# A change to a kernel

A Trainium2 kernel in Tile. Each change is traced through the code before it is run; then its result is given, and at the end why.

## The inputs

The reference program's inputs, by name, type and shape:

~~~text
x: float32 [128, 32, 512]
itok_B_78_3631: int32 [128]
L0_cond_log_dt: float32 [32]
L0_cond_C: float32 [32, 64, 2]
L0_cond_log_A_real: float32 [32, 64]
L0_cond_A_imag: float32 [32, 64]
L0_cond_D: float32 [32]
L0_ffn_gate_w: float32 [16, 512]
L0_ffn_bias: float32 [16]
L0_ffn_Wg: float32 [16, 256, 512]
L0_ffn_Wu: float32 [16, 256, 512]
L0_ffn_Wd: float32 [16, 512, 256]
L0_ffn_Sg: float32 [256, 512]
L0_ffn_Su: float32 [256, 512]
L0_ffn_Sd: float32 [512, 256]
~~~

## The kernel

This version passes the check below.

~~~python
import math
from contextlib import ExitStack
import numpy as np
import concourse.bass as bass
import concourse.tile as tile
from concourse import mybir
from concourse.masks import make_identity
from concourse._compat import with_exitstack
F32 = mybir.dt.float32
BF16 = mybir.dt.bfloat16
F16 = mybir.dt.float16
I32 = mybir.dt.int32
AF = mybir.ActivationFunctionType
ALU = mybir.AluOpType
AX = mybir.AxisListType
PSUM = bass.MemoryType.PSUM
SYNC = mybir.DependencyInfo(mybir.DependencyClass.Sync, mybir.DependencyReason.DATA)
P = 128
B, H, L, N = 128, 32, 512, 64
E, TOPK, I = 16, 4, 256
KT = L // P
IT = I // P
HB = 4
NB = H // HB
TB = HB * P
NC2 = H * N // P
PAD = P
YW = L + E
R = 3
SPARE = 16
AHEAD = 4
NT = (B * H * TOPK - E) // P + E
WSZ = 2 * KT * I + IT * L
TWO_PI = 2.0 * math.pi
C1 = 6.28125
C2 = math.floor((TWO_PI - C1) * 2.0**20) / 2.0**20
C3 = TWO_PI - C1 - C2
LN2_1 = 45426.0 / 65536.0
LN2_2 = math.log(2.0) - LN2_1
SERIES = [1.0 / math.factorial(n) for n in range(7, 0, -1)]
LA, LB = 32, 16
ROUND = 1.5 * 2.0**23
@with_exitstack
def ssm_moe_kernel(
    ctx: ExitStack,
    tc: tile.TileContext,
    x: bass.AP,
    length: bass.AP,
    log_dt: bass.AP,
    c_ri: bass.AP,
    log_a: bass.AP,
    a_imag: bass.AP,
    d_skip: bass.AP,
    gate_w: bass.AP,
    bias: bass.AP,
    w_all: bass.AP,
    out: bass.AP,
):
    nc = tc.nc
    WD = 2 * KT * I
    const = ctx.enter_context(tc.tile_pool(name="const", bufs=1))
    big = ctx.enter_context(tc.tile_pool(name="big", bufs=1))
    xp = ctx.enter_context(tc.tile_pool(name="xp", bufs=2))
    fp = ctx.enter_context(tc.tile_pool(name="fp", bufs=2))
    sp = ctx.enter_context(tc.tile_pool(name="sp", bufs=2))
    d1 = ctx.enter_context(tc.tile_pool(name="d1", bufs=1, space=bass.MemoryType.DRAM))
    ps_m = ctx.enter_context(tc.tile_pool(name="ps_m", bufs=2, space=PSUM))
    ps_g = ctx.enter_context(tc.tile_pool(name="ps_g", bufs=2, space=PSUM))
    ps_u = ctx.enter_context(tc.tile_pool(name="ps_u", bufs=2, space=PSUM))
    ps_o = ctx.enter_context(tc.tile_pool(name="ps_o", bufs=2, space=PSUM))
    conv = ctx.enter_context(ExitStack())
    ks1 = conv.enter_context(tc.tile_pool(name="ks1", bufs=1))
    yp = conv.enter_context(tc.tile_pool(name="yp", bufs=2))
    def small(name, shape, src, dtype=F32):
        t = const.tile(shape, dtype, tag=name, name=name)
        nc.sync.dma_start(out=t, in_=src)
        return t
    logs = const.tile([P, 2, NC2], F32, tag="logs", name="logs")
    for j in range(2):
        nc.sync.dma_start(
            out=logs[j * N : (j + 1) * N, 0, :], in_=log_dt[j].partition_broadcast(N)
        )
    nc.sync.dma_start(out=logs[:, 1, :], in_=log_a)
    aim = small("aim", [P, NC2], a_imag)
    cc = small("cc", [P, 2, NC2], c_ri)
    dsk = const.tile([LA, H, LB], F32, tag="dsk", name="dsk")
    nc.gpsimd.memset(dsk, 0.0)
    nc.sync.dma_start(out=dsk[LA - 1 : LA, :, LB - 1], in_=d_skip)
    len_row_i = small("len_row_i", [P, B], length.partition_broadcast(P), I32)
    len_col_i = small("len_col_i", [P, 1], length.unsqueeze(1), I32)
    bias_b = small("bias_b", [P, E], bias.partition_broadcast(P))
    gw = small("gw", [P, KT, E], gate_w)
    yT = big.tile([P, KT, H * P], F32, tag="yT", name="yT")
    ring = big.tile([P, R, WSZ], F32, tag="ring", name="ring")
    ring_flat = ring.rearrange("p r w -> p (r w)")
    w_sh = ring[:, R - 1, :]
    y_rows = d1.tile([B * H, YW], F32, tag="y_rows", name="y_rows")
    out_bh = out[: B * H, :].rearrange("(b h) l -> b h l", h=H)
    def load_x(tb, name):
        t = xp.tile([P, HB, L], F32, tag="x", name=f"{name}{tb}")
        nc.sync.dma_start(out=t, in_=x[:, tb * HB : (tb + 1) * HB, :])
        return t
    ident = const.tile([P, P], F32, tag="ident", name="ident")
    make_identity(nc, ident)
    def iota(name, pattern, base, mult=0, shape=None):
        t = const.tile(shape or [P, pattern[0][1]], F32, tag=name, name=name)
        nc.gpsimd.iota(
            t,
            pattern,
            base=base,
            channel_multiplier=mult,
            allow_small_or_imprecise_dtypes=True,
        )
        return t
    lpos = iota("lpos", [[-1, L]], L - 1)
    cpos = iota("cpos", [[1, P]], 0)
    tpos = iota("tpos", [[1, NT]], 0)
    epos = iota("epos", [[1, E]], 0)
    ppos = iota("ppos", [[0, 1]], 0, 1)
    lab = const.tile([P, LA + LB], F32, tag="lab", name="lab")
    for part, n, step in ((lab[:, :LA], LA, LB), (lab[:, LA:], LB, 1)):
        nc.gpsimd.iota(
            part,
            [[-step, n]],
            base=step * (n - 1),
            channel_multiplier=0,
            allow_small_or_imprecise_dtypes=True,
        )
    half_pi = const.tile([P, 1], F32, tag="half_pi", name="half_pi")
    nc.gpsimd.memset(half_pi, math.pi / 2)
    ones = const.tile([P, P], BF16, tag="ones", name="ones")
    nc.gpsimd.memset(ones, 1.0)
    before = const.tile([P, E, E], BF16, tag="before", name="before")
    nc.gpsimd.memset(before, 1.0)
    nc.gpsimd.affine_select(
        out=before,
        in_=before,
        compare_op=ALU.is_gt,
        fill=0.0,
        base=0,
        pattern=[[1, E], [-1, E]],
        channel_multiplier=0,
    )
    upto = const.tile([E, E], BF16, tag="upto", name="upto")
    nc.gpsimd.memset(upto, 1.0)
    nc.gpsimd.affine_select(
        out=upto,
        in_=upto,
        compare_op=ALU.is_ge,
        fill=0.0,
        base=0,
        pattern=[[1, E]],
        channel_multiplier=-1,
    )
    less = const.tile([E, P], BF16, tag="less", name="less")
    nc.gpsimd.memset(less, -float(KT - 1))
    run_on = const.tile([P, E, H], F32, tag="run_on", name="run_on")
    nc.gpsimd.memset(run_on, 1.0)
    nc.gpsimd.memset(run_on[:, :, 0:1], 0.0)
    len_col = const.tile([P, 1], F32, tag="len_col", name="len_col")
    nc.vector.tensor_copy(len_col, len_col_i)
    key_row = const.tile([P, B], F32, tag="key_row", name="key_row")
    nc.vector.tensor_copy(key_row, len_row_i)
    key_col = const.tile([P, 1], F32, tag="key_col", name="key_col")
    for key, raw, own in ((key_row, key_row, cpos), (key_col, len_col, ppos)):
        nc.vector.tensor_scalar(key, raw, 0.0, float(L), ALU.max, ALU.min)
        nc.vector.scalar_tensor_tensor(key, key, float(P), own, ALU.mult, ALU.subtract)
    longer = const.tile([P, B], BF16, tag="longer", name="longer")
    nc.vector.tensor_scalar(longer, key_row, key_col, None, ALU.is_lt)
    reach = const.tile([P, KT], BF16, tag="reach", name="reach")
    nc.vector.memset(reach, 1.0)
    for n in range(1, KT):
        nc.vector.tensor_scalar(
            reach[:, n : n + 1], len_col, float(n * P), None, ALU.is_gt
        )
    def ptile(name):
        return const.tile([P, NC2], F32, tag=name, name=name)
    def reduce_angle(r, k):
        nc.vector.tensor_scalar(k, r, 1.0 / TWO_PI, ROUND, ALU.mult, ALU.add)
        nc.vector.tensor_scalar(k, k, ROUND, None, ALU.subtract)
        for part in (C1, C2, C3):
            nc.vector.scalar_tensor_tensor(r, k, -part, r, ALU.mult, ALU.add)
        nc.vector.tensor_scalar(r, r, -math.pi, math.pi, ALU.max, ALU.min)
    def exp_parts(v, q, k, s):
        nc.vector.tensor_scalar(v, v, -87.0, 88.0, ALU.max, ALU.min)
        nc.vector.tensor_scalar(k, v, 1.0 / math.log(2.0), ROUND, ALU.mult, ALU.add)
        nc.vector.tensor_scalar(k, k, ROUND, None, ALU.subtract)
        for part in (LN2_1, LN2_2):
            nc.vector.scalar_tensor_tensor(v, k, -part, v, ALU.mult, ALU.add)
        nc.vector.tensor_scalar(q, v, SERIES[0], None, ALU.mult)
        for c in SERIES[1:]:
            nc.vector.scalar_tensor_tensor(q, q, c, v, ALU.add, ALU.mult)
        nc.vector.tensor_scalar(s, k, 127.0, 2.0**23, ALU.add, ALU.mult)
    def exp_into(dst, v, name):
        shape = list(v.shape)
        k, q = (ks1.tile(shape, F32, tag=f"exp_{t}", name=f"{name}_{t}") for t in "kq")
        s = ks1.tile(shape, I32, tag="exp_s", name=f"{name}_s")
        exp_parts(v, q, k, s)
        nc.vector.scalar_tensor_tensor(dst, q, 1.0, s.bitcast(F32), ALU.add, ALU.mult)
    NX = LA + LB
    CHUNKS = ((0, 2), (2, 4), (6, 4), (10, 6))
    NMAX = max(n for _, n in CHUNKS)
    WMAX = NMAX * NX
    def wide(name, w, dtype=F32, most=WMAX):
        return ks1.tile([P, most], dtype, tag=name, name=f"{name}{w}")[:, :w]
    dn = const.tile([P, 2, NC2], F32, tag="dn", name="dn")
    exp_into(dn.rearrange("p a c -> p (a c)"), logs.rearrange("p a c -> p (a c)"), "dn")
    dt, nar = dn[:, 0, :], dn[:, 1, :]
    dta_r, dta_i = ptile("dta_r"), ptile("dta_i")
    nc.vector.scalar_tensor_tensor(dta_r, nar, -1.0, dt, ALU.mult, ALU.mult)
    nc.vector.tensor_mul(dta_i, aim, dt)
    f_r = ks1.tile([P, NC2, 2, LB], F32, tag="f_r", name="f_r")
    f_i = ks1.tile([P, NC2, 2, LB], F32, tag="f_i", name="f_i")
    nc.gpsimd.memset(f_r, 0.0)
    nc.gpsimd.memset(f_i, 0.0)
    zero = const.tile([2 * NMAX, PAD], F32, tag="zero", name="zero")
    nc.gpsimd.memset(zero, 0.0)
    def waves(c0, n, lead):
        w = lead + n * NX
        v, r, k, q = (wide(t, w) for t in ("wv", "wr", "wk", "wq"))
        s, mag = wide("ws", w, I32), wide("wm", w)
        def pairs(t):
            return t[:, lead:].rearrange("p (c x) -> p c x", x=NX)
        by_l = lab.unsqueeze(1).to_broadcast([P, n, NX])
        nc.vector.tensor_mul(
            pairs(r), by_l, dta_i[:, c0 : c0 + n].unsqueeze(2).to_broadcast([P, n, NX])
        )
        nc.gpsimd.tensor_mul(
            pairs(v), by_l, dta_r[:, c0 : c0 + n].unsqueeze(2).to_broadcast([P, n, NX])
        )
        if lead:
            nc.vector.tensor_copy(r[:, :lead], dta_i)
            nc.vector.tensor_copy(v[:, :lead], dta_r)
        reduce_angle(r, k)
        nc.vector.scalar_tensor_tensor(k, r, -1.0, r, ALU.mult, ALU.max)
        nc.scalar.activation(k, k, AF.Sin, bias=half_pi, scale=-1.0)
        half = None
        if lead:
            half = ptile("half")
            nc.scalar.activation(half, r[:, :lead], AF.Sin, scale=0.5)
        nc.scalar.activation(r, r, AF.Sin)
        exp_parts(v, q, wide("we", w), s)
        s = s.bitcast(F32)
        nc.vector.scalar_tensor_tensor(mag, q, 1.0, s, ALU.add, ALU.mult)
        return tuple(pairs(t) for t in (mag, k, r)), (mag, q, s, r, half)
    first, (mag, q, s, r, half) = waves(*CHUNKS[0], NC2)
    t0, t1, t2, t3 = (ptile(f"t{i}") for i in range(4))
    ex, em1, er, ei = mag[:, :NC2], ptile("em1"), ptile("er"), ptile("ei")
    nc.vector.tensor_mul(t1, q[:, :NC2], s[:, :NC2])
    nc.vector.scalar_tensor_tensor(em1, s[:, :NC2], -1.0, t1, ALU.add, ALU.add)
    nc.vector.tensor_mul(t0, half, half)
    nc.vector.scalar_tensor_tensor(t0, t0, -2.0, ex, ALU.mult, ALU.mult)
    nc.vector.tensor_add(er, t0, em1)
    nc.vector.tensor_mul(ei, ex, r[:, :NC2])
    c_r, c_i = cc[:, 0, :], cc[:, 1, :]
    nr, ni = ptile("nr"), ptile("ni")
    nc.vector.tensor_mul(t0, c_r, er)
    nc.vector.tensor_mul(t1, c_i, ei)
    nc.vector.tensor_sub(nr, t0, t1)
    nc.vector.tensor_mul(t0, c_r, ei)
    nc.vector.tensor_mul(t1, c_i, er)
    nc.vector.tensor_add(ni, t0, t1)
    rd, m0, m1 = ptile("rd"), ptile("m0"), ptile("m1")
    nc.gpsimd.tensor_mul(m0, nar, nar)
    nc.gpsimd.tensor_mul(m1, aim, aim)
    nc.gpsimd.tensor_add(m0, m0, m1)
    nc.vector.reciprocal(rd, m0)
    nc.vector.tensor_mul(t0, ni, aim)
    nc.vector.tensor_mul(t1, nr, nar)
    nc.vector.tensor_sub(t0, t0, t1)
    nc.vector.tensor_mul(t2, ni, nar)
    nc.vector.tensor_mul(t3, nr, aim)
    nc.vector.tensor_add(t2, t2, t3)
    ct_r, ct_i = ptile("ct_r"), ptile("ct_i")
    nc.vector.scalar_tensor_tensor(ct_r, t0, 2.0, rd, ALU.mult, ALU.mult)
    nc.vector.scalar_tensor_tensor(ct_i, t2, 2.0, rd, ALU.mult, ALU.mult)
    kd_of, strip = {}, {}
    def kernels(c0, n, mag, cos, sin):
        cs = slice(c0, c0 + n)
        for j in range(2):
            rows = slice(j * N, (j + 1) * N)
            nc.vector.tensor_mul(f_r[rows, cs, j, :], cos[rows, :, LA:], mag[rows, :, LA:])
            nc.gpsimd.tensor_mul(f_i[rows, cs, j, :], sin[rows, :, LA:], mag[rows, :, LA:])
        shape = [P, n, LA]
        e_r, e_i, g_r, g_i, g_t = (
            wide(t, n * LA, most=NMAX * LA).rearrange("p (c a) -> p c a", a=LA)
            for t in ("ge_r", "ge_i", "gg_r", "gg_i", "gg_t")
        )
        nc.vector.tensor_mul(e_r, cos[:, :, :LA], mag[:, :, :LA])
        nc.gpsimd.tensor_mul(e_i, sin[:, :, :LA], mag[:, :, :LA])
        by_r = ct_r[:, cs].unsqueeze(2).to_broadcast(shape)
        by_i = ct_i[:, cs].unsqueeze(2).to_broadcast(shape)
        nc.vector.tensor_mul(g_r, e_r, by_r)
        nc.gpsimd.tensor_mul(g_t, e_i, by_i)
        nc.vector.tensor_add(g_r, g_r, g_t)
        nc.vector.tensor_mul(g_i, e_r, by_i)
        nc.gpsimd.tensor_mul(e_i, e_i, by_r)
        nc.vector.tensor_sub(g_i, g_i, e_i)
        pk = ps_o.tile([P, n, 2 * LB], F32, tag="o", name=f"pk{c0}")
        for c in range(n):
            for g, f in ((g_r, f_r), (g_i, f_i)):
                nc.tensor.matmul(
                    pk[:LA, c, :],
                    lhsT=g[:, c, :],
                    rhs=f[:, c0 + c, :, :].rearrange("p j b -> p (j b)"),
                    start=(f is f_r),
                    stop=(f is f_i),
                )
        krow = ks1.tile([LA, 2 * NMAX, LB], F32, tag="krow", name=f"krow{c0}")[:, : 2 * n, :]
        nc.vector.tensor_add(
            krow,
            pk[:LA, :, :].rearrange("a c (j b) -> a (c j) b", j=2),
            dsk[:, 2 * c0 : 2 * (c0 + n), :],
        )
        kd = d1.tile([2 * n, L + PAD], F32, tag=f"kd{c0}", name=f"kd{c0}")
        nc.sync.dma_start(out=kd[:, L:], in_=zero[: 2 * n, :])
        nc.sync.dma_start(out=kd[:, :L].rearrange("h (a b) -> a h b", a=LA), in_=krow)
        for h in range(2 * c0, 2 * (c0 + n)):
            kd_of[h] = kd[h - 2 * c0 : h - 2 * c0 + 1, :]
    def kernel_strip(tb):
        s = ks1.tile([P, HB, L], F32, tag="strip", name=f"strip{tb}", bufs=2)
        each = 1 if tb == 0 else HB
        for q in range(0, HB, each):
            kd = kd_of[tb * HB + q]
            nc.sync.dma_start(
                out=s[:, q : q + each, :],
                in_=bass.AP(kd.tensor, kd.offset, [[1, P], [PAD + L, each], [1, L]]),
            )
        strip[tb] = s
    def convolve(tb, q, xb, yb):
        h = tb * HB + q
        px = ps_m.tile([P, KT, P], F32, tag="m", name=f"px{h}")
        for jt in range(KT):
            nc.tensor.transpose(px[:, jt, :], xb[:, q, jt * P : (jt + 1) * P], ident)
        xT = xp.tile([P, KT, P], F32, tag="xT", name=f"xT{h}")
        nc.scalar.copy(xT, px)
        py = ps_g.tile([P, L], F32, tag="g", name=f"py{h}")
        for jt in range(KT):
            nc.tensor.matmul(
                py[:, : L - jt * P],
                lhsT=xT[:, jt, :],
                rhs=strip[tb][:, q, jt * P :],
                start=(jt == 0),
                stop=(jt == KT - 1),
            )
        nc.vector.scalar_tensor_tensor(
            yb[:, q, :L], lpos, len_col, py, ALU.is_lt, ALU.mult
        )
        pt = ps_u.tile([P, KT, P], F32, tag="u", name=f"pt{h}")
        for kt in range(KT):
            nc.tensor.transpose(pt[:, kt, :], yb[:, q, kt * P : (kt + 1) * P], ident)
        nc.scalar.copy(yT[:, :, h * P : (h + 1) * P], pt)
    sel = const.tile([P, E, H], F32, tag="sel", name="sel")
    rank_all = const.tile([P, H, E], F32, tag="rank_all", name="rank_all")
    def route(tb, yb):
        hs = slice(tb * HB, (tb + 1) * HB)
        pg = ps_o.tile([P, 512], F32, tag="o", name=f"pg{tb}")
        for q in range(HB):
            h = tb * HB + q
            for lt in range(KT):
                nc.tensor.matmul(
                    pg[:, q * E : (q + 1) * E],
                    lhsT=yT[:, lt, h * P : (h + 1) * P],
                    rhs=gw[:, lt, :],
                    start=(lt == 0),
                    stop=(lt == KT - 1),
                )
        s = sp.tile([P, HB, E], F32, tag="s", name=f"s{tb}")
        neg = sp.tile([P, HB * E], F32, tag="neg", name=f"neg{tb}")
        nc.vector.tensor_scalar(neg, pg[:, : HB * E], -1.0, None, ALU.mult)
        s_flat = s.rearrange("p q e -> p (q e)")
        exp_into(neg, neg, f"sig{tb}")
        nc.vector.tensor_scalar(neg, neg, 1.0, None, ALU.add)
        nc.vector.reciprocal(s_flat, neg)
        nc.vector.tensor_add(s, s, bias_b.unsqueeze(1).to_broadcast([P, HB, E]))
        other = s.unsqueeze(2).to_broadcast([P, HB, E, E])
        own = s.unsqueeze(3).to_broadcast([P, HB, E, E])
        gt = ks1.tile([P, HB, E, E], BF16, tag="gt", name=f"gt{tb}")
        eq = ks1.tile([P, HB, E, E], BF16, tag="eq", name=f"eq{tb}")
        nc.vector.tensor_tensor(gt, other, own, ALU.is_gt)
        nc.vector.tensor_tensor(eq, other, own, ALU.is_equal)
        nc.vector.tensor_mul(eq, eq, before.unsqueeze(1).to_broadcast([P, HB, E, E]))
        nc.vector.tensor_add(gt, gt, eq)
        rank = rank_all[:, hs, :]
        nc.vector.tensor_reduce(rank, gt, AX.X, ALU.add)
        nc.vector.tensor_scalar(
            sel[:, :, hs].rearrange("p e q -> p q e"), rank, float(TOPK), None, ALU.is_lt
        )
        nc.vector.scalar_tensor_tensor(s, rank, float(TOPK), s, ALU.is_lt, ALU.mult)
        tot = sp.tile([P, HB], F32, tag="tot", name=f"tot{tb}")
        nc.vector.tensor_reduce(tot, s, AX.X, ALU.add)
        nc.vector.tensor_scalar(tot, tot, 1e-20, None, ALU.add)
        inv = sp.tile([P, HB], F32, tag="inv", name=f"inv{tb}")
        nc.vector.reciprocal(inv, tot)
        nc.vector.tensor_mul(
            yb[:, :, L:], s, inv.unsqueeze(2).to_broadcast([P, HB, E])
        )
        nc.sync.dma_start(
            out=y_rows.rearrange("(b h) w -> b h w", h=H)[:, hs, :], in_=yb
        )
    def shared(tb):
        ts = slice(tb * TB, (tb + 1) * TB)
        xb = load_x(tb, "xr")
        z = fp.tile([P, IT, TB], F32, tag="z", name=f"z{tb}")
        for it in range(IT):
            pg = ps_g.tile([P, TB], F32, tag="g", name=f"g{tb}_{it}")
            pu = ps_u.tile([P, TB], F32, tag="u", name=f"u{tb}_{it}")
            for ps, w0 in ((pg, 0), (pu, I)):
                for kt in range(KT):
                    c0 = kt * 2 * I + w0 + it * P
                    nc.tensor.matmul(
                        ps,
                        lhsT=w_sh[:, c0 : c0 + P],
                        rhs=yT[:, kt, ts],
                        start=(kt == 0),
                        stop=(kt == KT - 1),
                    )
            sg = fp.tile([P, TB], F32, tag="sg", name=f"sg{tb}_{it}")
            nc.scalar.activation(sg, pg, AF.Silu)
            nc.vector.tensor_mul(z[:, it, :], sg, pu)
        for q in range(HB):
            po = ps_o.tile([P, L], F32, tag="o", name=f"o{tb}_{q}")
            for it in range(IT):
                c0 = WD + it * L
                nc.tensor.matmul(
                    po,
                    lhsT=z[:, it, q * P : (q + 1) * P],
                    rhs=w_sh[:, c0 : c0 + L],
                    start=(it == 0),
                    stop=(it == IT - 1),
                )
            nc.vector.tensor_add(xb[:, q, :], po, xb[:, q, :])
        return nc.sync.dma_start(out=out_bh[:, tb * HB : (tb + 1) * HB, :], in_=xb)
    def ctile(name, shape, dtype=F32):
        return cst.tile(shape, dtype, tag=name, name=name)
    def floor_div(out_, in_, by, n):
        nc.vector.tensor_scalar(
            out_, in_, 1.0 / by, -(by - 1) / (2.0 * by), ALU.mult, ALU.add
        )
        nc.vector.tensor_scalar(out_, out_, ROUND, None, ALU.add)
        nc.vector.tensor_scalar(out_, out_, ROUND, None, ALU.subtract)
    made = {}
    def slots():
        cnt = ctile("cnt", [P, E], BF16)
        cnt_f = ctile("cnt_f", [P, E])
        nc.vector.tensor_reduce(cnt_f, sel, AX.X, ALU.add)
        nc.vector.tensor_copy(cnt, cnt_f)
        yield
        pe = ps_m.tile([E, KT], F32, tag="m", name="pe")
        nc.tensor.matmul(pe, lhsT=cnt, rhs=reach, start=True, stop=True)
        many = ctile("many", [E, KT])
        nc.vector.tensor_copy(many, pe)
        nu, nu_b = ctile("nu", [E, 2]), ctile("nu_b", [E, 2], BF16)
        ntl, used = nu[:, 0:1], nu[:, 1:2]
        nc.vector.tensor_scalar(ntl, many[:, 0:1], float(P - 1), None, ALU.add)
        floor_div(ntl, ntl, P, 1)
        nc.vector.tensor_scalar(used, ntl, 0.0, None, ALU.is_gt)
        nc.vector.tensor_copy(nu_b, nu)
        pt = ps_m.tile([E, 2], F32, tag="m", name="pt_e")
        nc.tensor.matmul(pt, lhsT=upto, rhs=nu_b, start=True, stop=True)
        ends = ctile("ends", [E, 2])
        nc.vector.tensor_copy(ends, pt)
        tend, uend = ends[:, 0:1], ends[:, 1:2]
        tstart = ctile("tstart", [E, 1])
        nc.vector.tensor_sub(tstart, tend, ntl)
        first_slot = ctile("first_slot", [E, E], BF16)
        nc.vector.tensor_scalar(
            first_slot, ident[:E, :E], tstart, float(P), ALU.mult, ALU.mult
        )
        base = ps_m.tile([P, E], F32, tag="m", name="base")
        nc.tensor.matmul(base, lhsT=longer, rhs=cnt, start=True, stop=False)
        nc.tensor.matmul(base, lhsT=ones[:E, :], rhs=first_slot, start=False, stop=True)
        pos = ctile("pos", [P, E, H])
        nc.vector.tensor_tensor_scan(
            pos.rearrange("p e h -> p (e h)"),
            run_on.rearrange("p e h -> p (e h)"),
            sel.rearrange("p e h -> p (e h)"),
            0.0,
            ALU.mult,
            ALU.add,
        )
        nc.vector.tensor_sub(pos, pos, sel)
        nc.vector.tensor_add(pos, pos, base.unsqueeze(2).to_broadcast([P, E, H]))
        slot = ctile("slot", [P, TOPK, H])
        pick = ctile("pick", [P, H, E])
        for k in range(TOPK):
            nc.vector.scalar_tensor_tensor(
                pick, rank_all, float(k), pos.rearrange("p e h -> p h e"), ALU.is_equal, ALU.mult
            )
            nc.vector.tensor_reduce(slot[:, k, :], pick, AX.X, ALU.add)
        stl, srow = ctile("stl", [P, TOPK, H]), ctile("srow", [P, TOPK, H])
        floor_div(stl, slot, P, TOPK * H)
        nc.vector.scalar_tensor_tensor(srow, stl, -float(P), slot, ALU.mult, ALU.add)
        t_e = tpos[:E, :]
        marks = ctile("marks", [E, KT + 1, NT], BF16)
        upto_n = ctile("upto_n", [E, KT - 1])
        nc.vector.tensor_scalar(
            upto_n, many[:, 1:], 1.0 / P, tstart, ALU.mult, ALU.add
        )
        nc.vector.tensor_scalar(marks[:, 0, :], t_e, tend, None, ALU.is_ge)
        nc.vector.tensor_scalar(marks[:, KT, :], t_e, tstart, None, ALU.is_lt)
        for n in range(1, KT):
            nc.vector.tensor_scalar(
                marks[:, n, :], t_e, upto_n[:, n - 1 : n], None, ALU.is_lt
            )
        used_b = ctile("used_b", [E, P], BF16)
        nc.vector.tensor_scalar(used_b, ones[:E, :], used, None, ALU.mult)
        pr = ps_m.tile([P, 3, NT], F32, tag="m", name="pr")
        nc.tensor.matmul(pr[:, 0, :], lhsT=ones[:E, :], rhs=marks[:, 0, :], start=True, stop=True)
        nc.tensor.matmul(pr[:, 1, :], lhsT=used_b, rhs=marks[:, 0, :], start=True, stop=True)
        for n in range(1, KT):
            nc.tensor.matmul(
                pr[:, 2, :], lhsT=ones[:E, :], rhs=marks[:, n, :], start=(n == 1), stop=False
            )
        nc.tensor.matmul(pr[:, 2, :], lhsT=less, rhs=marks[:, KT, :], start=False, stop=True)
        rows3 = ctile("rows3", [P, 3, NT])
        nc.scalar.copy(rows3, pr)
        num = rows3[:, 1, :]
        ntk = ctile("ntk", [P, NT], I32)
        nc.vector.tensor_scalar(ntk, rows3[:, 2, :], 1.0, None, ALU.add)
        texp = ctile("texp", [P, NT])
        nc.vector.tensor_scalar(texp, rows3[:, 0, :], float(E - 1), None, ALU.min)
        nc.vector.tensor_scalar(
            marks[:, 1, :], num[:E, :], float(R - 1), uend, ALU.add, ALU.is_ge
        )
        nc.vector.tensor_scalar(marks[:, 2, : R - 1], t_e[:, : R - 1], uend, None, ALU.is_ge)
        pl = ps_m.tile([P, 2, NT], F32, tag="m", name="pl")
        nc.tensor.matmul(pl[:, 0, :], lhsT=ones[:E, :], rhs=marks[:, 1, :], start=True, stop=True)
        nc.tensor.matmul(
            pl[:, 1, : R - 1], lhsT=ones[:E, :], rhs=marks[:, 2, : R - 1], start=True, stop=True
        )
        lexp, lexp0 = ctile("lexp", [1, NT], I32), ctile("lexp0", [1, R - 1], I32)
        nc.vector.tensor_scalar(lexp, pl[:1, 0, :], float(E - 1), None, ALU.min)
        nc.vector.tensor_scalar(lexp0, pl[:1, 1, : R - 1], float(E - 1), None, ALU.min)
        def trow(name, dtype=F32):
            return ctile(name, [1, NT], dtype)
        def mod_r(dst, src, add):
            nc.vector.tensor_scalar(
                dst, src, 1.0 / R, add / R - (R - 1) / (2.0 * R), ALU.mult, ALU.add
            )
            nc.vector.tensor_scalar(dst, dst, ROUND, None, ALU.add)
            nc.vector.tensor_scalar(dst, dst, ROUND, -float(R), ALU.subtract, ALU.mult)
            nc.vector.scalar_tensor_tensor(dst, src, float(add), dst, ALU.add, ALU.add)
        place, first = trow("place"), trow("first")
        woff, loff, load = trow("woff", I32), trow("loff", I32), trow("load", I32)
        mod_r(place, num[:1, :], 0)
        nc.vector.tensor_scalar(woff, place, float(WSZ), None, ALU.mult)
        mod_r(place, num[:1, :], R - 1)
        nc.vector.tensor_scalar(loff, place, float(WSZ), None, ALU.mult)
        nc.vector.memset(first, 1.0)
        nc.vector.tensor_tensor(first[:, 1:], num[:1, 1:], num[:1, : NT - 1], ALU.is_gt)
        nc.vector.scalar_tensor_tensor(
            load, pl[:1, 0, :], float(E), first, ALU.is_lt, ALU.mult
        )
        fresh = trow("fresh", I32)
        nc.vector.tensor_copy(fresh, first)
        made.update(
            texp=texp, woff=woff, load=load, loff=loff, lexp=lexp, lexp0=lexp0, ntk=ntk, fresh=fresh
        )
        yield
        HALF = B * H // 2
        tok = ctile("tok", [P, H])
        nc.gpsimd.iota(
            tok,
            [[1, H]],
            base=-HALF,
            channel_multiplier=H,
            allow_small_or_imprecise_dtypes=True,
        )
        nc.vector.scalar_tensor_tensor(tok, tok, 0.0, tok, ALU.is_ge, ALU.add)
        cpos_h, tpos_h = ctile("cpos_h", [P, P], F16), ctile("tpos_h", [P, NT], F16)
        nc.vector.tensor_copy(cpos_h, cpos)
        nc.vector.tensor_copy(tpos_h, tpos)
        pa = ps_m.tile([P, NT], F32, tag="m", name="pa")
        n = 0
        for h in range(H):
            for k in range(TOPK):
                rows = sp.tile([P, P], F16, tag="rows", name=f"rows{h}_{k}", bufs=4)
                cols = sp.tile([P, NT], F16, tag="cols", name=f"cols{h}_{k}", bufs=4)
                nc.vector.tensor_scalar(
                    rows, cpos_h, srow[:, k, h : h + 1], None, ALU.is_equal
                )
                nc.vector.tensor_scalar(
                    cols,
                    tpos_h,
                    stl[:, k, h : h + 1],
                    tok[:, h : h + 1],
                    ALU.is_equal,
                    ALU.mult,
                )
                nc.tensor.matmul(
                    pa, lhsT=rows, rhs=cols, start=(n == 0), stop=(n == H * TOPK - 1)
                )
                n += 1
                if n % 22 == 0:
                    yield
        empty, row, late = ctile("empty", [P, NT]), ctile("row", [P, NT]), ctile("late", [P, NT])
        get, put = ctile("get", [P, NT], I32), ctile("put", [P, NT], I32)
        nc.vector.tensor_scalar(empty, pa, 0.0, None, ALU.is_equal)
        nc.vector.tensor_scalar(late, pa, 0.0, None, ALU.is_gt)
        nc.vector.scalar_tensor_tensor(row, pa, float(HALF), late, ALU.add, ALU.subtract)
        nc.vector.tensor_copy(get, row)
        spare = ctile("spare", [P, SPARE, SPARE])
        nc.gpsimd.iota(
            spare,
            [[0, SPARE], [P, SPARE]],
            base=B * H - HALF,
            channel_multiplier=1,
            allow_small_or_imprecise_dtypes=True,
        )
        nc.vector.tensor_mul(empty, empty, spare.rearrange("p a b -> p (a b)")[:, :NT])
        nc.vector.tensor_add(put, empty, row)
        made.update(get=get, put=put)
    kernels(*CHUNKS[0], *first)
    kernel_strip(0)
    xb = load_x(0, "x")
    nc.sync.dma_start(out=w_sh, in_=w_all[E])
    later = list(CHUNKS[1:])
    for tb in range(NB):
        yb = yp.tile([P, HB, YW], F32, tag="yb", name=f"yb{tb}")
        x_next = load_x(tb + 1, "x") if tb + 1 < NB else None
        for q in range(HB):
            convolve(tb, q, xb, yb)
        if later:
            c0, n = later.pop(0)
            kernels(c0, n, *waves(c0, n, 0)[0])
        if tb + 1 < NB:
            kernel_strip(tb + 1)
        route(tb, yb)
        xb = x_next
    conv.close()
    cst = ctx.enter_context(tc.tile_pool(name="cst", bufs=1))
    gp = ctx.enter_context(tc.tile_pool(name="gp", bufs=2))
    inits, making = [], slots()
    for tb in range(NB):
        inits.append(shared(tb))
        next(making, None)
    for _ in making:
        pass
    get, put, texp, woff, load, loff, lexp, lexp0, ntk, fresh = (
        made[t]
        for t in "get put texp woff load loff lexp lexp0 ntk fresh".split()
    )
    def dep(of, on, why):
        tc.add_manual_dep(of.ins, on.ins.name, SYNC, reason=why)
    def load_expert(e, dst, cond=None):
        return nc.sync.dma_start(
            out=dst, in_=w_all[bass.ds(e, 1)].rearrange("o p w -> p (o w)"), cond=cond
        )
    loads = []
    yg, yt, wts, zs, w0s, k_ts = {}, {}, {}, {}, {}, {}
    adds, marks = inits, {}
    def gather(t):
        yg[t] = gp.tile([P, YW], F32, tag="yg", name=f"yg{t}", bufs=AHEAD + 2)
        nc.gpsimd.indirect_dma_start(
            out=yg[t],
            out_offset=None,
            in_=y_rows[:, :],
            in_offset=bass.IndirectOffsetOnAxis(ap=get[:, t : t + 1], axis=0),
        )
    def tokens(t):
        pt = ps_m.tile([P, KT, P], F32, tag="m", name=f"gt{t}")
        for kt in range(KT):
            nc.tensor.transpose(pt[:, kt, :], yg[t][:, kt * P : (kt + 1) * P], ident)
        yt[t] = gp.tile([P, KT, P], F32, tag="yt", name=f"yt{t}")
        nc.scalar.copy(yt[t], pt)
        wts[t] = gp.tile([P, 1], F32, tag="wt", name=f"wt{t}")
        junk = gp.tile([P, E], F32, tag="junk", name=f"junk{t}")
        nc.vector.scalar_tensor_tensor(
            junk, epos, texp[:, t : t + 1], yg[t][:, L:], ALU.is_equal, ALU.mult, accum_out=wts[t]
        )
    def in_ring(t, mm):
        for other in loads[t + 1 :]:
            tc.declare_no_dep(mm.ins, other.ins, reason="another place of the ring")
        dep(mm, loads[t], "the tile's expert")
    def registers(t):
        w0s[t] = nc.tensor.value_load(
            woff[0:1, t : t + 1], min_val=0, max_val=(R - 1) * WSZ
        )
        k_ts[t] = nc.tensor.value_load(ntk[0:1, t : t + 1], min_val=1, max_val=KT)
    def inner(t):
        pgu = ps_g.tile([P, 2 * I], F32, tag="g", name=f"gu{t}")
        k_t = k_ts[t]
        def products(n):
            for q in range(KT - n, KT):
                mm = nc.tensor.matmul(
                    pgu,
                    lhsT=yt[t][:, q, :],
                    rhs=ring_flat[:, bass.ds(w0s[t] + q * 2 * I, 2 * I)],
                    start=(q == KT - n),
                    stop=(q == KT - 1),
                )
                in_ring(t, mm)
        with tc.If(k_t > 2) as many:
            with tc.If(k_t > 3) as all4:
                products(4)
            with all4.Else():
                products(3)
        with many.Else():
            with tc.If(k_t > 1) as two:
                products(2)
            with two.Else():
                products(1)
        sg = gp.tile([P, I], F32, tag="sgt", name=f"sgt{t}")
        nc.scalar.activation(sg, pgu[:, :I], AF.Silu)
        zs[t] = gp.tile([P, I], F32, tag="zt", name=f"zt{t}")
        nc.vector.scalar_tensor_tensor(zs[t], pgu[:, I:], wts[t], sg, ALU.mult, ALU.mult)
    def turn(t):
        pz = ps_u.tile([P, IT, P], F32, tag="u", name=f"pz{t}")
        for it in range(IT):
            nc.tensor.transpose(pz[:, it, :], zs[t][:, it * P : (it + 1) * P], ident)
        zs[t] = gp.tile([P, IT, P], F32, tag="zT", name=f"zT{t}")
        nc.vector.tensor_copy(zs[t], pz)
    def outer(t):
        po = ps_o.tile([P, L], F32, tag="o", name=f"po{t}")
        for it in range(IT):
            mm = nc.tensor.matmul(
                po,
                lhsT=zs[t][:, it, :],
                rhs=ring_flat[:, bass.ds(w0s[t] + WD + it * L, L)],
                start=(it == 0),
                stop=(it == IT - 1),
            )
            in_ring(t, mm)
        ob = gp.tile([P, L], F32, tag="ob", name=f"ob{t}", bufs=3)
        nc.vector.tensor_copy(ob, po)
        add = nc.gpsimd.indirect_dma_start(
            out=out,
            out_offset=bass.IndirectOffsetOnAxis(ap=put[:, t : t + 1], axis=0),
            in_=ob,
            in_offset=None,
            compute_op=ALU.add,
        )
        dep(add, marks[t], "the rows it adds to")
        for other in adds:
            tc.declare_no_dep(add.ins, other.ins, reason="other rows, or behind the mark")
        adds.append(add)
    def order(t):
        new = nc.sync.value_load(fresh[0:1, t : t + 1], min_val=0, max_val=1)
        with tc.If(new > 0):
            wait = nc.sync.nop()
            for other in adds:
                dep(wait, other, "the rows they add to")
        marks[t] = nc.sync.nop()
    with tc.manual_schedule(engines=None):
        for j in range(R - 1):
            e = nc.sync.value_load(lexp0[0:1, j : j + 1], min_val=0, max_val=E - 1)
            loads.append(load_expert(e, ring[:, j, :]))
        for t in range(AHEAD):
            gather(t)
        for step in range(NT + 2):
            if step + AHEAD < NT:
                gather(step + AHEAD)
            else:
                nc.gpsimd.nop()
            if step >= 2:
                order(step - 2)
                turn(step - 2)
            if step < NT:
                tokens(step)
            if 1 <= step <= NT:
                inner(step - 1)
            if step >= 2:
                outer(step - 2)
            if step < NT:
                registers(step)
            if 1 <= step < NT:
                t = step - 1
                e = nc.sync.value_load(lexp[0:1, t : t + 1], min_val=0, max_val=E - 1)
                at = nc.sync.value_load(loff[0:1, t : t + 1], min_val=0, max_val=(R - 1) * WSZ)
                go = nc.sync.value_load(load[0:1, t : t + 1], min_val=0, max_val=1)
                ld = load_expert(e, ring_flat[:, bass.ds(at, WSZ)], go)
                for other in loads:
                    tc.declare_no_dep(ld.ins, other.ins, reason="another place of the ring")
                loads.append(ld)
def _laid_out(inputs):
    a = {k: np.asarray(v) for k, v in inputs.items()}
    wg, wu, wd = (
        np.concatenate([a[f"L0_ffn_W{k}"], a[f"L0_ffn_S{k}"][None]], axis=0) for k in "gud"
    )
    rows = E + 1
    wg, wu = (
        w[..., ::-1].reshape(rows, I, KT, P).transpose(0, 3, 2, 1) for w in (wg, wu)
    )
    wgu = np.concatenate([wg, wu], axis=3).reshape(rows, P, KT * 2 * I)
    wd = wd.reshape(rows, L, IT, P).transpose(0, 3, 2, 1).reshape(rows, P, IT * L)
    laid = {
        "x": a["x"],
        "length": a["itok_B_78_3631"],
        "log_dt": a["L0_cond_log_dt"].reshape(NC2, 2).T,
        "c_ri": a["L0_cond_C"].reshape(NC2, P, 2).transpose(1, 2, 0),
        "log_a": a["L0_cond_log_A_real"].reshape(NC2, P).T,
        "a_imag": a["L0_cond_A_imag"].reshape(NC2, P).T,
        "d_skip": a["L0_cond_D"].reshape(1, H),
        "gate_w": a["L0_ffn_gate_w"][:, ::-1].reshape(E, KT, P).transpose(2, 1, 0),
        "bias": a["L0_ffn_bias"],
        "w_all": np.concatenate([wgu, wd], axis=2),
    }
    return {k: np.ascontiguousarray(v) for k, v in laid.items()}
def kernel(**inputs):
    import concourse.bacc as bacc
    from concourse.bass_utils import run_bass_kernel_spmd
    nc = bacc.Bacc("TRN2", target_bir_lowering=False, num_devices=1)
    arrays, args = {}, []
    for name, a in _laid_out(inputs).items():
        arrays[f"in_{name}"] = a
        args.append(
            nc.dram_tensor(
                f"in_{name}", a.shape, mybir.dt.from_np(a.dtype), kind="ExternalInput"
            ).ap()
        )
    args.append(nc.dram_tensor("out_0", (B * H + SPARE * P, L), F32, kind="ExternalOutput").ap())
    with tile.TileContext(nc) as tc:
        ssm_moe_kernel(tc, *args)
    r = run_bass_kernel_spmd(nc, [arrays], core_ids=[0])
    return np.asarray(r.results[0]["out_0"])[: B * H].reshape(B, H, L)
~~~

## The check

Each version is built for the chip and then run in the instruction-level simulator with its race detector on. The run must end, and the outputs must be finite and agree with the reference within bounds. A version can fail by a data race, a semaphore race, a deadlock, NaN or inf, wrong values, a read of memory that it has not written, or a refusal by the build. The simulator fills memory that was never written with NaN and refuses most reads of bytes that still belong to an earlier tile. Tile gives a tile its slot at its first write; tiles of one tag take their slots in the order in which the code first writes them, while other ready work may be reordered; a deadlock over slots is found when the kernel is built.

## Change 1, to the kernel above

~~~diff
--- before.py
+++ after.py
@@ -30,6 +30,7 @@
 SPARE = 16
 AHEAD = 4
 NT = (B * H * TOPK - E) // P + E
+NT_MIN = B * H * TOPK // P
 WSZ = 2 * KT * I + IT * L
 TWO_PI = 2.0 * math.pi
 C1 = 6.28125
@@ -554,8 +555,10 @@
         )
         fresh = trow("fresh", I32)
         nc.vector.tensor_copy(fresh, first)
+        full = trow("full", I32)
+        nc.vector.tensor_scalar(full, rows3[:1, 0, :], float(E), None, ALU.is_lt)
         made.update(
-            texp=texp, woff=woff, load=load, loff=loff, lexp=lexp, lexp0=lexp0, ntk=ntk, fresh=fresh
+            texp=texp, woff=woff, load=load, loff=loff, lexp=lexp, lexp0=lexp0, ntk=ntk, fresh=fresh, full=full
         )
         yield
         HALF = B * H // 2
@@ -637,9 +640,9 @@
         next(making, None)
     for _ in making:
         pass
-    get, put, texp, woff, load, loff, lexp, lexp0, ntk, fresh = (
+    get, put, texp, woff, load, loff, lexp, lexp0, ntk, fresh, full = (
         made[t]
-        for t in "get put texp woff load loff lexp lexp0 ntk fresh".split()
+        for t in "get put texp woff load loff lexp lexp0 ntk fresh full".split()
     )
     def dep(of, on, why):
         tc.add_manual_dep(of.ins, on.ins.name, SYNC, reason=why)
@@ -648,26 +651,42 @@
             out=dst, in_=w_all[bass.ds(e, 1)].rearrange("o p w -> p (o w)"), cond=cond
         )
     loads = []
-    yg, yt, wts, zs, w0s, k_ts = {}, {}, {}, {}, {}, {}
+    w0s, k_ts = {}, {}
+    def homes(pool, tag, shape, n):
+        return [pool.tile(shape, F32, tag=tag, name=f"{tag}_{i}", bufs=n) for i in range(n)]
+    yg = homes(gp, "yg", [P, YW], AHEAD + 2)
+    yt = homes(gp, "yt", [P, KT, P], 2)
+    wts = homes(gp, "wt", [P, 1], 4)
+    junks = homes(gp, "junk", [P, E], 2)
+    sgs = homes(gp, "sgt", [P, I], 2)
+    zs = homes(gp, "zt", [P, I], 2)
+    zts = homes(gp, "zT", [P, IT, P], 2)
+    obs = homes(gp, "ob", [P, L], 3)
+    p_t, p_gu = homes(ps_m, "m", [P, KT, P], 2), homes(ps_g, "g", [P, 2 * I], 2)
+    p_z, p_o = homes(ps_u, "u", [P, IT, P], 2), homes(ps_o, "o", [P, L], 2)
+    def at(tiles, t):
+        return tiles[t % len(tiles)]
     adds, marks = inits, {}
     def gather(t):
-        yg[t] = gp.tile([P, YW], F32, tag="yg", name=f"yg{t}", bufs=AHEAD + 2)
         nc.gpsimd.indirect_dma_start(
-            out=yg[t],
+            out=at(yg, t),
             out_offset=None,
             in_=y_rows[:, :],
             in_offset=bass.IndirectOffsetOnAxis(ap=get[:, t : t + 1], axis=0),
         )
     def tokens(t):
-        pt = ps_m.tile([P, KT, P], F32, tag="m", name=f"gt{t}")
+        pt = at(p_t, t)
         for kt in range(KT):
-            nc.tensor.transpose(pt[:, kt, :], yg[t][:, kt * P : (kt + 1) * P], ident)
-        yt[t] = gp.tile([P, KT, P], F32, tag="yt", name=f"yt{t}")
-        nc.scalar.copy(yt[t], pt)
-        wts[t] = gp.tile([P, 1], F32, tag="wt", name=f"wt{t}")
-        junk = gp.tile([P, E], F32, tag="junk", name=f"junk{t}")
+            nc.tensor.transpose(pt[:, kt, :], at(yg, t)[:, kt * P : (kt + 1) * P], ident)
+        nc.scalar.copy(at(yt, t), pt)
         nc.vector.scalar_tensor_tensor(
-            junk, epos, texp[:, t : t + 1], yg[t][:, L:], ALU.is_equal, ALU.mult, accum_out=wts[t]
+            at(junks, t),
+            epos,
+            texp[:, t : t + 1],
+            at(yg, t)[:, L:],
+            ALU.is_equal,
+            ALU.mult,
+            accum_out=at(wts, t),
         )
     def in_ring(t, mm):
         for other in loads[t + 1 :]:
@@ -679,13 +698,13 @@
         )
         k_ts[t] = nc.tensor.value_load(ntk[0:1, t : t + 1], min_val=1, max_val=KT)
     def inner(t):
-        pgu = ps_g.tile([P, 2 * I], F32, tag="g", name=f"gu{t}")
+        pgu = at(p_gu, t)
         k_t = k_ts[t]
         def products(n):
             for q in range(KT - n, KT):
                 mm = nc.tensor.matmul(
                     pgu,
-                    lhsT=yt[t][:, q, :],
+                    lhsT=at(yt, t)[:, q, :],
                     rhs=ring_flat[:, bass.ds(w0s[t] + q * 2 * I, 2 * I)],
                     start=(q == KT - n),
                     stop=(q == KT - 1),
@@ -701,28 +720,29 @@
                 products(2)
             with two.Else():
                 products(1)
-        sg = gp.tile([P, I], F32, tag="sgt", name=f"sgt{t}")
+        sg = at(sgs, t)
         nc.scalar.activation(sg, pgu[:, :I], AF.Silu)
-        zs[t] = gp.tile([P, I], F32, tag="zt", name=f"zt{t}")
-        nc.vector.scalar_tensor_tensor(zs[t], pgu[:, I:], wts[t], sg, ALU.mult, ALU.mult)
+        nc.vector.scalar_tensor_tensor(
+            at(zs, t), pgu[:, I:], at(wts, t), sg, ALU.mult, ALU.mult
+        )
     def turn(t):
-        pz = ps_u.tile([P, IT, P], F32, tag="u", name=f"pz{t}")
         for it in range(IT):
-            nc.tensor.transpose(pz[:, it, :], zs[t][:, it * P : (it + 1) * P], ident)
-        zs[t] = gp.tile([P, IT, P], F32, tag="zT", name=f"zT{t}")
-        nc.vector.tensor_copy(zs[t], pz)
+            nc.tensor.transpose(
+                at(p_z, t)[:, it, :], at(zs, t)[:, it * P : (it + 1) * P], ident
+            )
+        nc.vector.tensor_copy(at(zts, t), at(p_z, t))
     def outer(t):
-        po = ps_o.tile([P, L], F32, tag="o", name=f"po{t}")
+        po = at(p_o, t)
         for it in range(IT):
             mm = nc.tensor.matmul(
                 po,
-                lhsT=zs[t][:, it, :],
+                lhsT=at(zts, t)[:, it, :],
                 rhs=ring_flat[:, bass.ds(w0s[t] + WD + it * L, L)],
                 start=(it == 0),
                 stop=(it == IT - 1),
             )
             in_ring(t, mm)
-        ob = gp.tile([P, L], F32, tag="ob", name=f"ob{t}", bufs=3)
+        ob = at(obs, t)
         nc.vector.tensor_copy(ob, po)
         add = nc.gpsimd.indirect_dma_start(
             out=out,
@@ -748,7 +768,7 @@
             loads.append(load_expert(e, ring[:, j, :]))
         for t in range(AHEAD):
             gather(t)
-        for step in range(NT + 2):
+        def turn_of(step):
             if step + AHEAD < NT:
                 gather(step + AHEAD)
             else:
@@ -767,12 +787,24 @@
             if 1 <= step < NT:
                 t = step - 1
                 e = nc.sync.value_load(lexp[0:1, t : t + 1], min_val=0, max_val=E - 1)
-                at = nc.sync.value_load(loff[0:1, t : t + 1], min_val=0, max_val=(R - 1) * WSZ)
+                to = nc.sync.value_load(loff[0:1, t : t + 1], min_val=0, max_val=(R - 1) * WSZ)
                 go = nc.sync.value_load(load[0:1, t : t + 1], min_val=0, max_val=1)
-                ld = load_expert(e, ring_flat[:, bass.ds(at, WSZ)], go)
+                ld = load_expert(e, ring_flat[:, bass.ds(to, WSZ)], go)
                 for other in loads:
                     tc.declare_no_dep(ld.ins, other.ins, reason="another place of the ring")
                 loads.append(ld)
+        for step in range(NT_MIN + 2):
+            turn_of(step)
+        def rest(step):
+            if step == NT + 2:
+                return
+            _, (some,) = nc.values_load_multi_w_load_instructions(
+                full[0:1, step - 2 : step - 1], min_val=0, max_val=1
+            )
+            with tc.If(some > 0):
+                turn_of(step)
+                rest(step + 1)
+        rest(NT_MIN + 2)
 def _laid_out(inputs):
     a = {k: np.asarray(v) for k, v in inputs.items()}
     wg, wu, wd = (
~~~

### Trace

1. The diff, hunk by hunk.
- `NT_MIN = B*H*TOPK // P` = 16384/128 = 128. `NT` = (16384−16)//128 + 16 = 127 + 16 = 143.
- New row `full` [1, NT] I32 in `cst`, written by DVE from `rows3[:1, 0, :] < E` and passed through `made`.
- The per-trip tiles become fixed "homes". Pool `gp`: yg×6, yt×2, wt×4, junk×2, sgt×2, zt×2, zT×2, ob×3. PSUM tags m, g, u, o: two each. `at(tiles, t)` picks `t % len`.
- `gather`, `tokens`, `inner`, `turn`, `outer` use `at(...)`; `zs` and `zts` are now separate lists.
- The loop body becomes `turn_of(step)`; the register `at` is renamed `to`.
- Steps 0..129 run unconditionally. Steps 130..144 run in nested `tc.If(some > 0)` on `full[step-2]`.

2. Is `full` the right flag? `marks[:, 0, :]` is `t_e >= tend`, and `pr[:, 0, :]` sums it over the 16 experts. The sum is 16 exactly when t ≥ the last `tend`, the total tile count T. So `full[t]` = 1 for t < T, and it is monotone. `rows3` is written by `nc.scalar.copy(rows3, pr)` over all of [P, 3, NT] before the read. The I32 output from a DVE compare matches the form of `load`. Since Σ ceil(cnt/128) ≥ 128, T ≥ NT_MIN, and T ≤ 143.

3. Does every used tile finish? Tile t needs `tokens` at step t, `inner` at t+1, and `turn`/`outer` at t+2.
- Step s ≥ 130 runs only if s−2 < T, and the nesting requires all earlier steps to have run, which monotonicity gives.
- T = 128: tile 127 ends at step 129, unconditional; step 130 reads `full[128]` = 0 and skips.
- T = 136: the last step run is 137, `outer(135)`.
- T = 143: step 144 reads `full[142]`, in range; `rest(145)` returns.
- A skipped tile is empty, and its `put` points at spare rows ≥ B·H, which `kernel` slices off with `[: B * H]`. The returned rows lose nothing.

4. Home reuse, in code order within a step: gather(s+4), order, turn(s−2), tokens(s), inner(s−1), outer(s−2).
- `yg` (6): gather(s+4) writes slot (s+4)%6 = (s−2)%6, last read by tokens(s−2). At s = 2, slot 0 receives tile 6 after tokens(0). Live tiles s..s+4 hold five different slots.
- `yt` (2): written at step s into s%2, read at s+1; inner(s−1) in step s reads the other slot.
- `wts` (4): written at step t, read at t+1, rewritten at t+4.
- `zs` (2): inner(s−1) writes (s−1)%2; turn(s−2) reads s%2 earlier in the same step. Tile s−2 was written at step s−1 and its slot is rewritten at s+1.
- `zts`, `p_z`, `p_o`, `p_t`, `p_gu`, `sgs`: written and read within one step, rewritten two steps later.
- `obs` (3): the copy for t+3 rewrites the source of scatter t. Both name the same tile, so Tile tracks this write-after-read; the `declare_no_dep` calls cover only add against add, matmul against load, and load against load.
No slot is rewritten before its reader in program order.

5. PSUM state on reuse. Each group opens with `start=(q == KT - n)` or `start=(it == 0)`. The Trainium skill, "PSUM — Partial Sum Buffer", states that such a matmul clears the written bits of the bank, so stale sums are overwritten. `p_gu` and `p_o` are 512 fp32 wide, one bank each. The transposes into `p_t` and `p_z` rewrite every column later copied. Eight homes fill the eight banks of four pools with bufs=2, the count these pools already had.

6. Can the homes get slots? Each tag has as many homes as slots. A slot comes at first write, and the earlier tiles of tags m, g, u, o (`pa`, `pl`, and the `g`/`u`/`o` tiles of `shared`) have their last readers traced before the loop. `pa` is read by `empty`, `late`, `row`, none of which depends on `p_t`. All homes are first written by step 4 at the latest (`obs[2]` at outer(2)), outside the new `If` blocks, except that `p_gu` is first written in the four-way branch, as `pgu` was. No home waits on a release that follows it.

7. SBUF growth: `wt` goes from 2 to 4 slots of 32 bytes, and `full` adds 576 bytes. That is too small to need a sum.

8. Name clash: `at` is now a function of the kernel scope, and `turn_of` assigns `to`, so nothing shadows it. `zs` is no longer reassigned.

9. Ring loads inside the branches. For empty tiles `load` = (pl < E)·first; there `num` is the count of used experts U, num+2 ≥ every `uend`, the sum is 16, and `load` = 0. Skipped steps therefore drop no expert load. The load at step s (t = s−1) is `loads[t+2]`, first depended on by tile t+2 at step s+2, which is the same or a deeper branch. `dep(mm, loads[t])` always points to an instruction that executed before: outer level or an enclosing branch.

10. Scatter ordering inside the branches. `order(s−2)` makes its `wait` depend on every entry of `adds`, each traced before the loop or in an earlier step that ran if this step runs. `marks[t]` and `add` lie in the same step. The Trainium skill, "DMA: Bandwidth & Descriptors", warns that accumulating DMAs on the same bytes lose writes unless the later waits for the earlier's semaphore. `dep(wait, other, ...)` and `dep(add, marks[t], ...)` supply that wait at every change of expert, unchanged in steps 130..144. Tiles of one expert name disjoint token rows. Spare rows repeat only at t and t+16, and an empty row arises in an expert's last tile, with a fresh mark before any later expert.

11. Registers across branch edges. `w0s[t]` is loaded at the end of step t and used at t+1 and t+2; `w0s[128]`, `w0s[129]` and `k_ts[129]` are defined outside and used inside. Definitions always dominate uses, since later steps nest deeper. Each `some` is used once, at its `If`. Depth reaches 15 plus the two inner levels; the Trainium skill does not say whether the build limits this depth. The source of `values_load_multi_w_load_instructions`, and of how Tile carries manual dependencies and outstanding DMAs over a branch edge, is not printed.

12. Work left at a skip. After the last executed step T+1, gathers up to T+5 and `inner(T)` have no consumer. Their indices come from `get`, which for empty tiles is `pa + HALF` = row 2048, a written row of `y_rows`. For empty tiles `ntk` is 1 + 0, within `min_val=1`. These leftovers write only homes.

13. Weighing. The printed lines show no fault in indices, slot rotation, flags or skipped work. The riskiest new access is `nc.vector.tensor_copy(ob, po)` rewriting `at(obs, t)` while scatter t−3 may still read it, across a branch edge at step 130; it is closed by both naming one tile with no `declare_no_dep` between them. The remaining risk is a refusal by the build over nesting depth, registers or dependencies crossing branches, which the printed code cannot settle. The forecast is a pass.

Verdict before the run: it passes the check (chance of passing: 66 in 100).

### Result

The version passed the check. It also gave the right result on a Trainium2 chip.

## Why change 1 passed

A near version deadlocked:

~~~text
DeadlockException: Deadlock detected!
Tile yg135_16188 (needed by I-16187, BassTileConditionalBlock from kernel.py::787) is waiting for a slot of tag 'yg' of pool 'gp' (bufs=6); only 5 of that tag's slots are held (by yg130_15643, yg131_15746, yg132_15849, yg133_15952, yg134_16070), but this control-flow block can't start until as many are free as its body uses.
If the tiles on a line above must be live at the same time, raise bufs= for their tag or give some of them another tag.
  line 828, in kernel: with tile.TileContext(nc) as tc:
~~~

From that version to this one (the hunks that bear on the fault; 5 others are left out):

~~~diff
--- before.py
+++ after.py
@@ -652,10 +652,23 @@
         )
     loads = []
-    yg, yt, wts, zs, w0s, k_ts = {}, {}, {}, {}, {}, {}
+    w0s, k_ts = {}, {}
+    def homes(pool, tag, shape, n):
+        return [pool.tile(shape, F32, tag=tag, name=f"{tag}_{i}", bufs=n) for i in range(n)]
+    yg = homes(gp, "yg", [P, YW], AHEAD + 2)
+    yt = homes(gp, "yt", [P, KT, P], 2)
+    wts = homes(gp, "wt", [P, 1], 4)
+    junks = homes(gp, "junk", [P, E], 2)
+    sgs = homes(gp, "sgt", [P, I], 2)
+    zs = homes(gp, "zt", [P, I], 2)
+    zts = homes(gp, "zT", [P, IT, P], 2)
+    obs = homes(gp, "ob", [P, L], 3)
+    p_t, p_gu = homes(ps_m, "m", [P, KT, P], 2), homes(ps_g, "g", [P, 2 * I], 2)
+    p_z, p_o = homes(ps_u, "u", [P, IT, P], 2), homes(ps_o, "o", [P, L], 2)
+    def at(tiles, t):
+        return tiles[t % len(tiles)]
     adds, marks = inits, {}
     def gather(t):
-        yg[t] = gp.tile([P, YW], F32, tag="yg", name=f"yg{t}", bufs=AHEAD + 2)
         nc.gpsimd.indirect_dma_start(
-            out=yg[t],
+            out=at(yg, t),
             out_offset=None,
             in_=y_rows[:, :],
@@ -663,13 +676,16 @@
         )
     def tokens(t):
-        pt = ps_m.tile([P, KT, P], F32, tag="m", name=f"gt{t}")
+        pt = at(p_t, t)
         for kt in range(KT):
-            nc.tensor.transpose(pt[:, kt, :], yg[t][:, kt * P : (kt + 1) * P], ident)
-        yt[t] = gp.tile([P, KT, P], F32, tag="yt", name=f"yt{t}")
-        nc.scalar.copy(yt[t], pt)
-        wts[t] = gp.tile([P, 1], F32, tag="wt", name=f"wt{t}")
-        junk = gp.tile([P, E], F32, tag="junk", name=f"junk{t}")
+            nc.tensor.transpose(pt[:, kt, :], at(yg, t)[:, kt * P : (kt + 1) * P], ident)
+        nc.scalar.copy(at(yt, t), pt)
         nc.vector.scalar_tensor_tensor(
-            junk, epos, texp[:, t : t + 1], yg[t][:, L:], ALU.is_equal, ALU.mult, accum_out=wts[t]
+            at(junks, t),
+            epos,
+            texp[:, t : t + 1],
+            at(yg, t)[:, L:],
+            ALU.is_equal,
+            ALU.mult,
+            accum_out=at(wts, t),
         )
     def in_ring(t, mm):
~~~

The weak place is the tail of steps 130 to 144, which now runs in nested `tc.If(some > 0)` blocks while gathered tiles stay live across their edges. The deciding rule comes from the message: a control-flow block can be kept from starting when fewer slots of a tag are free than its body uses, unless its tiles got their slots before the block.

The near version kept `yg[t] = gp.tile(..., bufs=AHEAD + 2)` inside `gather`. `yg130` to `yg133` were gathered outside, at steps 126 to 129, and `yg134` at step 130. These five hold five of the six slots. The block that needs `yg135` is likely the one opened by `rest(131)`; its nested body gathers tiles 135 to 142 with one slot free. `yg130` is likely held until the enclosing block ends. The build deadlocked and gave no program. In the original kernel the same line was safe because no `If` enclosed `gather`.

`yg = homes(gp, "yg", [P, YW], AHEAD + 2)` closes this. The six tiles are first written by `gather(0)` to `gather(5)`, by step 1, so no block asks for a `yg` slot. Reuse is sound: `gather(s+4)` rewrites the home that `tokens(s-2)` read, under the same tile name, so Tile orders the two.

The trace in hindsight. Step 6 decided it: the homes take their slots outside the new blocks. Step 13 named the `ob` copy as riskiest; the near version shows slot allocation was.

Step 4 is false in "cover only add against add": `adds, marks = inits, {}` puts the stores of `shared` in `adds`, so the scatter-adds are also declared independent of those plain stores. The mark of tile 0, where `fresh` is 1, orders them, and the `ob` copy is not affected.

Step 10 is false in "repeat only at t and t+16": spare rows follow t mod 16 and also repeat at t+32 and onward. The fresh mark still orders them.

Step 11 is false in "15 plus the two inner levels": `inner` last runs at step 143, depth 14+2, and step 144 has 15+1, so the maximum is 16.

Step 11 rested on unprinted builder code. The result settles that nesting depth, registers and dependencies across branch edges build, and that they run in the steps that these inputs execute.

To carry over. When the tail of a software-pipelined Tile loop moves into nested `tc.If` blocks, list for each tag the tiles still live at each block's entry and the tiles first written inside its body. It is enough that the free slots cover the latter, or that the tiles got their slots before the block.
